# A change to a kernel

A Trainium2 kernel in raw Bass. Each change is traced through the code before it is run; then its result is given, and at the end why.

## The inputs

From the reference program:

~~~python
kernel_name = 'mk_vit_tower_d1_tok_img768_r4_dde462'
~~~

The reference program's inputs, by name, type and shape:

~~~text
x: float32 [2, 3, 64, 64]
L0_tok_ln_gamma: float32 [144]
L0_tok_ln_beta: float32 [144]
L0_tok_W: float32 [144, 192]
L0_tok_b: float32 [192]
L0_attn_W_attn: float32 [192, 576]
L0_attn_b_attn: float32 [576]
L0_attn_W_proj: float32 [192, 192]
L0_attn_b_proj: float32 [192]
L0_ffn_router_w: float32 [192, 4]
L0_ffn_router_b: float32 [4]
L0_ffn_w1: float32 [4, 192, 192]
L0_ffn_b1: float32 [4, 192]
L0_ffn_w2: float32 [4, 192, 192]
L0_ffn_b2: float32 [4, 192]
~~~

## The kernel

This version passes the check below.

~~~python
import concourse.bass as bass
from concourse import mybir
from contextlib import ExitStack
def vit_tower(nc, x, tok_gamma, tok_beta, tok_w, tok_b, w_attn, b_attn, w_proj, b_proj,
              router_w, router_b, w1, b1, w2, b2, out):
    fp32 = mybir.dt.float32
    fp32r = mybir.dt.float32r
    bf16 = mybir.dt.bfloat16
    ALU = mybir.AluOpType
    ACT = mybir.ActivationFunctionType
    AX = mybir.AxisListType
    P = 128
    B, C, IMG, _ = x.shape
    PATCH = 4
    SHIFT = PATCH // 2
    G = IMG // PATCH
    ROWS = C * PATCH
    KINDS = 3
    FK = ROWS * PATCH
    F = KINDS * FK
    FB = F - P
    D = tok_w.shape[1]
    DB = D - P
    S = G * G
    TPB = S // P
    NT = B * TPB
    TOK = B * S
    H = 12
    HS = D // H
    HG = 4
    NG = H // HG
    UNITS = B * NG
    PAIRS = H // 2
    SLOT = 4 * HS
    NE, HID = router_w.shape[1], w1.shape[2]
    NH = NE * HID
    HC = NH // P
    TOK_EPS = 1e-5
    EPS = 1e-5
    SCALE = float(HS) ** -0.5
    MASKED = -1e30
    START = (36,)
    FILL = {"tok_t": (0, 4, 0, 2), "tok": (0, 0, 0, 4), "x2_t": (0, 2)}
    STEADY = {("x2_t", 2): (("x2_t", 2), 1), ("turn", 1): (("max_t", 0), 3), ("scores", 0): (("max_t", 0), 6),
              ("max_t", 0): (("pv", 0), 5), ("turn", 3): (("pv", 0), 5)}
    OFF = float(2 ** 30)
    ctx = ExitStack()
    with ctx:
        def sb(name, shape, dt=fp32):
            return ctx.enter_context(nc.sbuf_tensor(name, shape, dt))
        def sem(name):
            return ctx.enter_context(nc.semaphore(name))
        img = sb("img", [B * G, ROWS, IMG])
        img_up = sb("img_up", [B * G, ROWS, IMG])
        first_up = img_up[0:B, :, :].rearrange("i (c r) w -> i c r w", c=C)
        patches = sb("patches", [B * G, G, F])
        tokens = sb("tokens", [P, NT, F])
        tokw_a = sb("tokw_a", [P, D])
        tokw_b = sb("tokw_b", [FB + 1, D])
        gb_a = sb("gb_a", [P, 2])
        gb_b = sb("gb_b", [FB, 2])
        qkvw = sb("qkvw", [P, 3, 3 * D])
        qkvw_hi = sb("qkvw_hi", [P, 3, 3 * D], fp32r)
        qkvw_lo = sb("qkvw_lo", [P, 2, 3 * D], fp32r)
        rw = sb("rw", [P, 3, NE])
        rw_hi = sb("rw_hi", [P, 3, NE], fp32r)
        rw_lo = sb("rw_lo", [P, 2, NE], fp32r)
        w1_sb = sb("w1_sb", [P, 3, NH])
        w1_hi = sb("w1_hi", [P, 3, NH], fp32r)
        w1_lo = sb("w1_lo", [P, 2, NH], fp32r)
        NB1, NB2 = 3 * D // DB, NH // DB
        bias_in = sb("bias_in", [DB, NB1 + NB2 + 1])
        bias_parts = sb("bias_parts", [DB, 2, NB1 + NB2 + 1], fp32r)
        qkv_bias = sb("qkv_bias", [2, 3 * D], fp32r)
        r_bias = sb("r_bias", [2, NE], fp32r)
        projw = sb("projw", [P, NG, D])
        w2_sb = sb("w2_sb", [P, HC, D])
        b2_sb = sb("b2_sb", [NE, D])
        b2_hi = sb("b2_hi", [NE, D], fp32r)
        b2_lo = sb("b2_lo", [NE, D], fp32r)
        ident = sb("ident", [P, P])
        ident_r = sb("ident_r", [P, P], fp32r)
        ident_b = sb("ident_b", [P, P], bf16)
        later = sb("later", [P, P], bf16)
        head_rows = sb("head_rows", [2 * HG, HG, P], bf16)
        expert_rows = sb("expert_rows", [NE + 2, NH])
        hid_rows = sb("hid_rows", [NE + 2, NH], fp32r)
        ones_r = sb("ones_r", [2, P], fp32r)
        ones = sb("ones", [P, 2 * HS])
        warm = sb("warm", [P, 512], bf16)
        first_act = sb("first_act", [P, 1])
        minus_half = sb("minus_half", [P, TPB])
        first_wins = sb("first_wins", [P, TPB, NE])
        stats = sb("stats", [P, NT, 6])
        mv = sb("mv", [P, NT, 2])
        var_eps = sb("var_eps", [P, NT])
        rstd = sb("rstd", [P, NT])
        xn = sb("xn", [P, NT, D])
        xs = sb("xs", [P, NT, 2, D], fp32r)
        xt = sb("xt", [P, 3, TOK], fp32r)
        ft_a = sb("ft_a", [P, TOK])
        ft_b = sb("ft_b", [FB + 1, TOK])
        h = sb("h", [P, NT, D])
        halves = sb("halves", [P, 2, 2 * H, 4, HS], fp32r)
        qk_t = sb("qk_t", [P, 2 * PAIRS, TOK], fp32r)
        v_aug = sb("v_aug", [P, NT, H, 2 * HS])
        neg_max = sb("neg_max", [P, 2, TPB, HG])
        max_parts = sb("max_parts", [P, 2, TPB, 2, HG], bf16)
        max_t = sb("max_t", [2 * HG, 2, S], bf16)
        probs = sb("probs", [P, 2, HG * (S + P)])
        recip = sb("recip", [P, 2, S])
        ctx_t = sb("ctx_t", [P, B, NG, S])
        best = sb("best", [P, NT])
        tie = sb("tie", [P, NT, NE])
        onehot = sb("onehot", [P, NT, NE])
        onehot_t = sb("onehot_t", [NE, TOK], fp32r)
        others_t = sb("others_t", [NE + 2, TOK], fp32r)
        hidden = sb("hidden", [P, B, HC, S])
        skip = sb("skip", [P, NT, D])
        result = sb("result", [P, NT, D])
        big = [ctx.enter_context(nc.psum_tensor(f"big{i}", [P, 3 * 512], fp32)) for i in range(2)]
        small = [ctx.enter_context(nc.psum_tensor(f"small{i}", [P, 512], fp32)) for i in range(2)]
        ORDER = []
        ORDER += [(stage, int(n)) for stage, n in (use.split() for use in (
            "tok_t 0, tok_t 1, tok 0, tok 1, tok_t 2, tok_t 3, split 0, tok 2, tok 3, x2_t 0,"
            "x2_t 1, split 1, qkv 0, qkv 1, turn 0, x2_t 2, x2_t 3, turn 1,"
            "weights 0, scores 0, scores 1, max_t 0, qkv 2, expo 0, qkv 3, max_t 1, scores 2, turn 2, turn 3, expo 1, pv 0,"
            "max_t 2, scores 3, expo 2, pv 1, max_t 3, scores 4, expo 3, pv 2, max_t 4, scores 5, expo 4,"
            "pv 3, proj 0, max_t 5, expo 5, norm 0, split 2, pv 4, x3_t 0, pv 5, route 0, hidden 0, proj 1, more 0,"
            "onehot_t 0, more 1, mask 0, norm 1, split 3, y 0, x3_t 1, y 1, route 1, hidden 1, onehot_t 1,"
            "more 2, more 3, mask 1, y 2, y 3").split(","))]
        BIG = [use for use in ORDER if use[0] in ("qkv", "turn", "scores", "expo", "x3_t", "hidden")]
        def small_bank(use):
            if use[0] in ("tok_t", "tok", "x2_t", "y"):
                return use[1] % 2
            return int(use[0] == "pv" and use[1] < UNITS - 1)
        SMALL = [[use for use in ORDER if use not in BIG and use[0] not in ("split", "weights", "norm", "more", "mask") and small_bank(use) == w]
                 for w in range(2)]
        def big_use(what):
            n = BIG.index(what)
            return n % 2, n // 2
        def small_use(what):
            w = 0 if what in SMALL[0] else 1
            return w, SMALL[w].index(what)
        img_in, up_in, zero_in = sem("img_in"), sem("up_in"), sem("zero_in")
        first_in = sem("first_in")
        pad_done = sem("pad_done")
        patches_done = sem("patches_done")
        tokens_in = [sem(f"tokens_in{t}") for t in range(NT)]
        tokw_in, qkvw_in, projw_in, rw_in = sem("tokw_in"), sem("qkvw_in"), sem("projw_in"), sem("rw_in")
        w1_in, w2_in = sem("w1_in"), sem("w2_in")
        gb_in = sem("gb_in")
        consts = sem("consts")
        idents = sem("idents")
        ones_set = sem("ones_set")
        stats_done, aggr_done = sem("stats_done"), sem("aggr_done")
        dve_step = sem("dve_step")
        pool_step = sem("pool_step")
        var_done = sem("var_done")
        rstd_done = sem("rstd_done")
        xn_done = sem("xn_done")
        ft_done, x2t_done, x3t_done = sem("ft_done"), sem("x2t_done"), sem("x3t_done")
        hi_done, lo_done = sem("hi_done"), sem("lo_done")
        turned, turned_rest = sem("turned"), sem("turned_rest")
        max_split = sem("max_split")
        maxt_done = sem("maxt_done")
        exp_done = sem("exp_done")
        causal_done = sem("causal_done")
        pv_out = sem("pv_out")
        qk_full = sem("qk_full")
        hidden_full = sem("hidden_full")
        others_set = sem("others_set")
        qkvw_hi_done, qkvw_lo_done = sem("qkvw_hi_done"), sem("qkvw_lo_done")
        weights_hi, weights_lo = sem("weights_hi"), sem("weights_lo")
        bias_loaded, bias_split, bias_rows, hid_set = (sem(n) for n in ("bias_loaded", "bias_split", "bias_rows", "hid_set"))
        bias_zero, bias_hi, hid_b1 = sem("bias_zero"), sem("bias_hi"), sem("hid_b1")
        xhi_done, xlo_done = sem("xhi_done"), sem("xlo_done")
        even_scores, even_shifted = sem("even_scores"), sem("even_shifted")
        onehot_done, onehott_done = sem("onehot_done"), sem("onehott_done")
        hidden_done = sem("hidden_done")
        skip_done = sem("skip_done")
        result_done = sem("result_done")
        out_done = sem("out_done")
        big_full = [sem(f"big_full{i}") for i in range(2)]
        small_full = [sem(f"small_full{i}") for i in range(2)]
        h_in, h_out, logit_in, max_done = sem("h_in"), sem("h_out"), sem("logit_in"), sem("max_done")
        warm_set, recip_done, proj_zero = sem("warm_set"), sem("recip_done"), sem("proj_zero")
        block = ctx.enter_context(nc.Block())
        def cols(t):
            return slice(P * t, P * t + P)
        def regroup(queue, t):
            i0 = B * (G // TPB) * (t % TPB) + t // TPB
            queue.dma_start(tokens[:, t, :],
                            patches[i0:i0 + B * (G // TPB) - 1:B, :, :]).then_inc(tokens_in[t], 16)
        def load_chunks(queue, dst, rows, done, blocks=1):
            for c, p0, r0, r1 in ((0, 0, 0, P), (1, 0, P, D), (1, DB, 0, DB), (2, 0, DB, D)):
                d = dst[p0:p0 + r1 - r0, c, :]
                if blocks > 1:
                    d = d.rearrange("d (e n) -> d e n", e=blocks)
                queue.dma_start(d, rows(slice(r0, r1))).then_inc(done, 16)
        @block.sync
        def _(sp):
            x_rows = x.rearrange("b c (i r) w -> b i c (r w)", r=PATCH)
            for b in range(B):
                sp.dma_start(img[b:B * G:B, :, :].rearrange("i (c r) w -> i c (r w)", c=C),
                             x_rows[b]).then_inc(img_in, 16)
            sp.dma_start(first_up[:, :, SHIFT:PATCH, :], x[:, :, 0:SHIFT, :]).then_inc(first_in, 16)
            planes = tok_w.rearrange("(q c) n -> c q n", c=F // 16)
            sp.dma_start(tokw_a[:], planes[0:P // 16]).then_inc(tokw_in, 16)
            sp.dma_start(tokw_b[0:FB, :], planes[P // 16:]).then_inc(tokw_in, 16)
            sp.wait_ge(patches_done, 4)
            for t in (0, 2):
                regroup(sp, t)
            sp.dma_start(tokw_b[FB:FB + 1, :], tok_b.rearrange("(a n) -> a n", a=1)).then_inc(tokw_in, 16)
            load_chunks(sp, qkvw, lambda r: w_attn[r], qkvw_in)
            sp.wait_ge(bias_split, 1)
            for i in range(2):
                sp.dma_start(qkv_bias[i:i + 1, :].bitcast(fp32), bias_parts[:, i, 0:NB1].bitcast(fp32)).then_inc(bias_rows, 16)
                sp.dma_start(r_bias[i:i + 1, :].bitcast(fp32), bias_parts[0:NE, i, NB1 + NB2:].bitcast(fp32)).then_inc(bias_rows, 16)
            sp.wait_ge(proj_zero, 1)
            heads = w_proj.rearrange("(g j d) n -> j d g n", g=NG, j=HG)
            for j in range(HG):
                sp.dma_start(projw[2 * HS * j:2 * HS * j + HS, :, :], heads[j]).then_inc(projw_in, 16)
            sp.dma_start(projw[HS:HS + 1, 0, :], b_proj.rearrange("(a n) -> a n", a=1)).then_inc(projw_in, 16)
            load_chunks(sp, rw, lambda r: router_w[r], rw_in)
            w1_v = w1.rearrange("e d n -> d e n")
            load_chunks(sp, w1_sb, lambda r: w1_v[r], w1_in, NE)
            sp.dma_start(w2_sb[:], w2.rearrange("e n d -> (e n) d").rearrange("(c p) d -> p c d", p=P))\
                .then_inc(w2_in, 16)
            sp.dma_start(b2_sb[:], b2).then_inc(w2_in, 16)
            sp.wait_ge(hid_set, 1)
            for i in range(2):
                sp.dma_start(hid_rows[NE + i:NE + i + 1, :].bitcast(fp32),
                             bias_parts[:, i, NB1:NB1 + NB2].bitcast(fp32)).then_inc(hid_b1, 16)
            for t in range(NT):
                sp.wait_ge(result_done, t + 1)
                sp.dma_start(out[t // TPB, cols(t % TPB), :], result[:, t, :]).then_inc(out_done, 16)
            sp.wait_ge(out_done, 16 * NT)
        @block.gpsimd
        def _(pool):
            step = [0]
            def link(ins):
                step[0] += 1
                ins.then_inc(pool_step, 1)
                pool.wait_ge(pool_step, step[0])
            link(nc.gpsimd.memset(ident[:], 0.0))
            link(nc.gpsimd.affine_select(out=ident[:], in_=ident[:], compare_op=ALU.not_equal, fill=1.0,
                                         base=0, pattern=[[-1, P]], channel_multiplier=1))
            nc.gpsimd.tensor_copy(ident_b[:], ident[:]).then_inc(idents, 1)
            link(nc.gpsimd.memset(minus_half[:], -0.5))
            link(nc.gpsimd.memset(later[:], 0.0))
            nc.gpsimd.affine_select(out=later[:], in_=later[:], compare_op=ALU.is_ge, fill=MASKED,
                                    base=0, pattern=[[-1, P]], channel_multiplier=1).then_inc(consts, 1)
            nc.gpsimd.memset(ones[:], 1.0).then_inc(consts, 1)
            nc.gpsimd.memset(bias_in[:], 0.0).then_inc(bias_zero, 1)
            pool.wait_ge(bias_zero, 1)
            with nc.allow_non_contiguous_dma(reason="small vectors"):
                pool.dma_start(bias_in[:, 0:NB1], b_attn.rearrange("(p c) -> p c", c=NB1)).then_inc(bias_loaded, 16)
                pool.dma_start(bias_in[:, NB1:NB1 + NB2],
                               b1.rearrange("e n -> (e n)").rearrange("(p c) -> p c", c=NB2)).then_inc(bias_loaded, 16)
                pool.dma_start(bias_in[0:NE, NB1 + NB2:], router_b.rearrange("(p c) -> p c", c=1))\
                    .then_inc(bias_loaded, 16)
            nc.gpsimd.memset(projw[:], 0.0).then_inc(proj_zero, 1)
            link(nc.gpsimd.memset(head_rows[:], 0.0))
            link(nc.gpsimd.affine_select(out=head_rows[:], in_=head_rows[:], compare_op=ALU.not_equal,
                                         fill=1.0, base=0, pattern=[[-1, HG], [0, P]], channel_multiplier=1))
            nc.gpsimd.affine_select(out=head_rows[:], in_=head_rows[:], compare_op=ALU.not_equal,
                                    fill=1.0, base=-HG, pattern=[[-1, HG], [0, P]],
                                    channel_multiplier=1).then_inc(consts, 1)
            pool.wait_ge(patches_done, 4)
            regroup(pool, 3)
            n_rstd = [0]
            def rstds(b):
                n_rstd[0] += 1
                pool.wait_ge(var_done, n_rstd[0])
                s = slice(TPB * b, TPB * b + TPB)
                nc.gpsimd.tensor_tensor(rstd[:, s], var_eps[:, s], minus_half[:], ALU.pow).then_inc(rstd_done, 1)
            def causal(u):
                pool.wait_ge(exp_done, u + 1)
                on = probs[:, u % 2, 0:HG * S].rearrange("p (g q) -> p g q", g=HG)[:, :, 0:P]
                off = probs[:, u % 2, HG * S:].rearrange("p (g q) -> p g q", g=HG)
                for blk in (on, off):
                    nc.gpsimd.affine_select(out=blk, in_=blk, compare_op=ALU.is_ge, fill=0.0, base=0,
                                            pattern=[[0, HG], [1, P]], channel_multiplier=-1)\
                        .then_inc(causal_done, 1)
            def skips(b):
                pool.wait_ge(xn_done, 2 * NT + TPB * b + TPB)
                s = slice(TPB * b, TPB * b + TPB)
                nc.gpsimd.tensor_tensor(skip[:, s, :], h[:, s, :], xn[:, s, 0:D], ALU.add)\
                    .then_inc(skip_done, 1)
            def low_halves(lo, w, hi, c):
                return nc.gpsimd.tensor_tensor(lo[:, c, :], w[:, c, :], hi[:, c, :].bitcast(fp32), ALU.subtract)
            rstds(0)
            rstds(1)
            for stage, n in ORDER:
                if stage == "expo":
                    causal(n)
                if stage == "tok" and n % TPB == TPB - 1:
                    rstds(n // TPB)
                    if n < TPB:
                        for c in range(2):
                            pool.wait_ge(qkvw_hi_done, c + 1)
                            low_halves(qkvw_lo, qkvw, qkvw_hi, c).then_inc(qkvw_lo_done, 1)
                if stage == "qkv" and n == 0:
                    link(nc.gpsimd.memset(expert_rows[:], 0.0))
                    ev = expert_rows[:].rearrange("e (f n) -> e f n", f=NE)
                    nc.gpsimd.affine_select(out=ev, in_=ev, compare_op=ALU.not_equal, fill=OFF, base=0,
                                            pattern=[[-1, NE], [0, HID]], channel_multiplier=1).then_inc(consts, 1)
                    for e in range(NE):
                        link(nc.gpsimd.memset(first_wins[:, :, e:e + 1], float(NE - e)))
                if stage == "weights":
                    pool.wait_ge(weights_hi, 5)
                    for lo, w, hi in ((rw_lo, rw, rw_hi), (w1_lo, w1_sb, w1_hi)):
                        for c in range(2):
                            low_halves(lo, w, hi, c).then_inc(weights_lo, 1)
                    nc.gpsimd.tensor_tensor(b2_lo[:], b2_sb[:], b2_hi[:].bitcast(fp32), ALU.subtract)\
                        .then_inc(weights_lo, 1)
                if stage == "proj":
                    rstds(n)
                    skips(n)
        @block.scalar
        def _(act):
            def affine_in(n, vec):
                planes = vec.rearrange("(q c a) -> c q a", c=F // 16, a=1)
                with nc.allow_non_contiguous_dma(reason="a small vector"):
                    act.dma_start(gb_a[:, n:n + 1], planes[0:P // 16]).then_inc(gb_in, 16)
                    act.dma_start(gb_b[0:FB, n:n + 1], planes[P // 16:]).then_inc(gb_in, 16)
            for b in range(B):
                rows = x[b, :, SHIFT:IMG - SHIFT, :].rearrange("c (i r) w -> i c (r w)", r=PATCH)
                act.dma_start(img_up[B + b:B * G:B, :, :].rearrange("i (c r) w -> i c (r w)", c=C),
                              rows).then_inc(up_in, 16)
            affine_in(0, tok_gamma)
            act.wait_ge(patches_done, 4)
            regroup(act, 1)
            affine_in(1, tok_beta)
            act.wait_ge(warm_set, 1)
            nc.scalar.activation(first_act[:], warm[:, 0:1], ACT.Identity)
            def small_in(what):
                w, n = small_use(what)
                act.wait_ge(small_full[w], n + 1)
                return w
            def tok_turned(t):
                w = small_in(("tok_t", t))
                nc.scalar.activation(ft_a[:, cols(t)], small[w][:, 0:P], ACT.Identity, bias=gb_a[:, 1:2],
                                     scale=gb_a[:, 0:1]).then_inc(ft_done, 1)
                nc.scalar.activation(ft_b[0:FB, cols(t)], small[w][0:FB, P:2 * P], ACT.Identity,
                                     bias=gb_b[:, 1:2], scale=gb_b[:, 0:1]).then_inc(ft_done, 1)
            def turned_copy(t):
                w = small_in(("x2_t", t))
                nc.scalar.activation(xt[:, :, cols(t)], small[w][:, 0:3 * P].rearrange("p (c q) -> p c q", c=3),
                                     ACT.Copy).then_inc(x2t_done, 1)
            def x_high(n):
                for t in range(TPB * (n % B), TPB * (n % B) + TPB):
                    act.wait_ge(xn_done, NT * (1 + n // B) + t + 1)
                    nc.scalar.activation(xs[:, t, 0, :], xn[:, t, :], ACT.Copy).then_inc(xhi_done, 1)
            def split_high(t):
                a, n = big_use(("qkv", t))
                act.wait_ge(qk_full, t + 1)
                if t >= 2:
                    a2, n2 = big_use(("turn", t - 2))
                    act.wait_ge(big_full[a2], n2 + 1)
                q = big[a][:, 0:D].rearrange("p (n d) -> p n d", n=H)
                k = big[a][:, D:2 * D].rearrange("p (n d) -> p n d", n=H)
                nc.scalar.activation(halves[:, t % 2, 0:H, 0:2, :], q.unsqueeze(2).to_broadcast([P, H, 2, HS]),
                                     ACT.Copy).then_inc(hi_done, 1)
                nc.scalar.activation(halves[:, t % 2, H:2 * H, 0:4:2, :],
                                     k.unsqueeze(2).to_broadcast([P, H, 2, HS]), ACT.Copy).then_inc(hi_done, 1)
                act.wait_ge(big_full[a], n + 1)
                v = big[a][:, 512:512 + D].rearrange("p (n d) -> p n d", n=H)
                nc.scalar.activation(v_aug[:, t, :, 0:HS], v, ACT.Copy).then_inc(hi_done, 1)
            def turned_halves(t):
                a, n = big_use(("turn", t))
                act.wait_ge(big_full[a], n + 1)
                nc.scalar.activation(qk_t[:, 0:8, cols(t)],
                                     big[a][:, 0:2 * 512].rearrange("p (n q) -> p n q", n=8),
                                     ACT.Copy).then_inc(turned, 1)
            def max_rows(u):
                w = small_in(("max_t", u))
                if u >= 2:
                    a, n = big_use(("expo", u - 2))
                    act.wait_ge(big_full[a], n + 1)
                src = small[w][0:2 * HG, 0:P].bitcast(bf16)
                nc.scalar.activation(max_t[:, u % 2, :], src, ACT.Copy).then_inc(maxt_done, 1)
            def exps(u):
                a, n = big_use(("expo", u))
                act.wait_ge(big_full[a], n + 1)
                if u >= 2:
                    w, m = small_use(("pv", u - 2))
                    act.wait_ge(small_full[w], m + 1)
                nc.scalar.activation(probs[:, u % 2, :], big[a][:, :], ACT.Exp, scale=SCALE).then_inc(exp_done, 1)
            def gelu(b):
                a, _ = big_use(("hidden", b))
                for c in range(0, HC, 2):
                    act.wait_ge(hidden_full, (HC * b + c) // 2 + 1)
                    nc.scalar.activation(hidden[:, b, c:c + 2, :],
                                         big[a][:, S * c:S * (c + 2)].rearrange("p (c q) -> p c q", c=2),
                                         ACT.Gelu).then_inc(hidden_done, 1)
            act.wait_ge(gb_in, 16 * 4)
            act.wait_ge(ones_set, 2)
            for stage, n in ORDER:
                if stage == "tok_t":
                    tok_turned(n)
                if stage == "tok_t" and n == 1:
                    act.wait_ge(qkvw_in, 16 * 4)
                    for c in range(3):
                        nc.scalar.activation(qkvw_hi[:, c, :], qkvw[:, c, :], ACT.Copy).then_inc(qkvw_hi_done, 1)
                if stage == "weights":
                    act.wait_ge(rw_in, 16 * 4)
                    nc.scalar.activation(rw_hi[:], rw[:], ACT.Copy).then_inc(weights_hi, 1)
                    act.wait_ge(w2_in, 16 * 2)
                    nc.scalar.activation(b2_hi[:], b2_sb[:], ACT.Copy).then_inc(weights_hi, 1)
                    act.wait_ge(w1_in, 16 * 4)
                    for c in range(3):
                        nc.scalar.activation(w1_hi[:, c, :], w1_sb[:, c, :], ACT.Copy).then_inc(weights_hi, 1)
                if stage == "split":
                    x_high(n)
                if stage == "x2_t":
                    turned_copy(n)
                if stage == "qkv":
                    split_high(n)
                if stage == "turn":
                    turned_halves(n)
                if stage == "max_t":
                    max_rows(n)
                if stage == "expo":
                    exps(n)
                if stage == "x3_t":
                    a, m = big_use(("x3_t", n))
                    act.wait_ge(big_full[a], m + 1)
                    for i in range(TPB):
                        nc.scalar.activation(xt[:, :, cols(TPB * n + i)],
                                             big[a][:, 512 * i:512 * i + 3 * P].rearrange("p (c q) -> p c q", c=3),
                                             ACT.Copy).then_inc(x3t_done, 1)
                if stage == "mask":
                    gelu(n)
        @block.vector
        def _(dve):
            step = [0]
            def link(ins):
                step[0] += 1
                ins.then_inc(dve_step, 1)
                dve.wait_ge(dve_step, step[0])
            def small_in(what):
                w, n = small_use(what)
                dve.wait_ge(small_full[w], n + 1)
                return w
            def big_in(what):
                a, n = big_use(what)
                dve.wait_ge(big_full[a], n + 1)
                return a
            nc.vector.memset(warm[:], 0.0).then_inc(warm_set, 1)
            nc.vector.memset(first_up[:, :, 0:SHIFT, :], 0.0).then_inc(zero_in, 1)
            nc.vector.memset(patches[:, 0, 2 * FK:3 * FK], 0.0).then_inc(pad_done, 1)
            nc.vector.memset(ft_b[:], 1.0).then_inc(ones_set, 1)
            dve.wait_ge(idents, 1)
            nc.vector.tensor_copy(ident_r[:], ident[:]).then_inc(idents, 1)
            def patch_view(k, j0=0):
                return patches[:, j0:G, FK * k:FK * k + FK].rearrange("p j (r c) -> p j r c", c=PATCH)
            dve.wait_ge(img_in, 16 * B)
            nc.vector.tensor_copy(patch_view(0), img[:].rearrange("p r (j c) -> p j r c", c=PATCH))\
                .then_inc(patches_done, 1)
            nc.vector.tensor_copy(
                patch_view(2, 1),
                img[:, :, SHIFT:IMG - SHIFT].rearrange("p r (j c) -> p j r c", c=PATCH)).then_inc(patches_done, 1)
            dve.wait_ge(pad_done, 1)
            nc.vector.tensor_copy(patch_view(2)[:, 0, :, SHIFT:PATCH], img[:, :, 0:SHIFT]).then_inc(patches_done, 1)
            dve.wait_ge(up_in, 16 * B)
            dve.wait_ge(first_in, 16)
            dve.wait_ge(zero_in, 1)
            nc.vector.tensor_copy(patch_view(1), img_up[:].rearrange("p r (j c) -> p j r c", c=PATCH))\
                .then_inc(patches_done, 1)
            n_rstd = [0]
            stats_of = [0]
            def variances(b, eps):
                ts = range(TPB * b, TPB * b + TPB)
                stats_of[0] += TPB
                dve.wait_ge(stats_done, stats_of[0])
                for t in ts:
                    nc.vector.bn_aggr(mv[:, t, :], stats[:, t, :]).then_inc(aggr_done, 1)
                dve.wait_ge(aggr_done, stats_of[0])
                nc.vector.tensor_scalar(var_eps[:, ts[0]:ts[-1] + 1], mv[:, ts[0]:ts[-1] + 1, 1], eps, None,
                                        ALU.add).then_inc(var_done, 1)
            def normalise(src, b, width):
                n_rstd[0] += 1
                dve.wait_ge(rstd_done, n_rstd[0])
                for t in range(TPB * b, TPB * b + TPB):
                    nc.vector.tensor_scalar(xn[:, t, 0:width], src[:, t, :], mv[:, t, 0:1], rstd[:, t:t + 1],
                                            ALU.subtract, ALU.mult).then_inc(xn_done, 1)
            def split_low(t):
                a, _ = big_use(("qkv", t))
                dve.wait_ge(hi_done, 3 * t + 2)
                q = big[a][:, 0:D].rearrange("p (n d) -> p n d", n=H)
                k = big[a][:, D:2 * D].rearrange("p (n d) -> p n d", n=H)
                wide = [P, H, 2, HS]
                for x_, rows, slots in ((q, slice(0, H), slice(2, 4)), (k, slice(H, 2 * H), slice(1, 4, 2))):
                    nc.vector.tensor_tensor(
                        halves[:, t % 2, rows, slots, :], x_.unsqueeze(2).to_broadcast(wide),
                        halves[:, t % 2, rows, 0, :].bitcast(fp32).unsqueeze(2).to_broadcast(wide),
                        ALU.subtract).then_inc(lo_done, 1)
            def turned_halves(t):
                a = big_in(("turn", t))
                nc.vector.tensor_copy(qk_t[:, 8:2 * PAIRS, cols(t)],
                                      big[a][:, 2 * 512:3 * 512].rearrange("p (n q) -> p n q", n=4))\
                    .then_inc(turned_rest, 1)
            def maxima(u):
                a = big_in(("scores", u))
                if u >= 2:
                    w, n = small_use(("max_t", u - 2))
                    dve.wait_ge(small_full[w], n + 1)
                p = u % 2
                nc.vector.tensor_reduce(neg_max[:, p, 0, :],
                                        big[a][:, 2 * 512:3 * 512].rearrange("p (g k) -> p g k", g=HG),
                                        AX.X, ALU.max, negate=True).then_inc(max_done, 1)
                nc.vector.tensor_reduce(neg_max[:, p, 1, :],
                                        big[a][:, 0:2 * 512].rearrange("p (g k) -> p g k", g=HG),
                                        AX.X, ALU.max, negate=True).then_inc(max_done, 1)
                dve.wait_ge(max_done, 2 * u + 2)
                link(nc.vector.tensor_copy(max_parts[:, p, :, 0, :], neg_max[:, p, :, :]))
                nc.vector.tensor_tensor(max_parts[:, p, :, 1, :], neg_max[:, p, :, :],
                                        max_parts[:, p, :, 0, :], ALU.subtract).then_inc(max_split, 1)
            def context(u):
                w = small_in(("pv", u))
                nc.vector.reciprocal(recip[:, u % 2, :], small[w][:, S:2 * S]).then_inc(recip_done, 1)
                dve.wait_ge(recip_done, u + 1)
                nc.vector.tensor_tensor(ctx_t[:, u // NG, u % NG, :], small[w][:, 0:S], recip[:, u % 2, :],
                                        ALU.mult).then_inc(pv_out, 1)
            def attention_out(b):
                w = small_in(("proj", b))
                s = slice(TPB * b, TPB * b + TPB)
                nc.vector.tensor_tensor(h[:, s, :], small[w][:, 0:TPB * D].rearrange("p (t d) -> p t d", t=TPB),
                                        h[:, s, :], ALU.add).then_inc(h_out, 1)
                dve.wait_ge(h_out, b + 1)
                for t in (TPB * b, TPB * b + 1):
                    nc.vector.bn_stats(stats[:, t, :], h[:, t, :]).then_inc(stats_done, 1)
            def route(b):
                w = small_in(("route", b))
                s = slice(TPB * b, TPB * b + TPB)
                logit = small[w][:, 0:TPB * NE].rearrange("p (t e) -> p t e", t=TPB)
                top = best[:, s].unsqueeze(2).to_broadcast([P, TPB, NE])
                link(nc.vector.tensor_reduce(best[:, s], logit, AX.X, ALU.max))
                nc.vector.tensor_tensor(tie[:, s, :], logit, top, ALU.is_equal).then_inc(logit_in, 1)
                dve.wait_ge(logit_in, b + 1)
                link(nc.vector.tensor_tensor(tie[:, s, :], tie[:, s, :], first_wins[:], ALU.mult))
                link(nc.vector.tensor_reduce(best[:, s], tie[:, s, :], AX.X, ALU.max))
                nc.vector.tensor_tensor(onehot[:, s, :], tie[:, s, :], top, ALU.is_equal)\
                    .then_inc(onehot_done, 1)
            def onehot_rows(b):
                w = small_in(("onehot_t", b))
                s = slice(S * b, S * b + S)
                dve.wait_ge(others_set, 1)
                nc.vector.tensor_scalar(others_t[0:NE, s], small[w][0:NE, 0:S], 1.0, None,
                                        ALU.subtract).then_inc(onehott_done, 1)
                nc.vector.tensor_copy(onehot_t[:, s], small[w][0:NE, 0:S]).then_inc(onehott_done, 1)
            def last_sum(t):
                w = small_in(("y", t))
                dve.wait_ge(skip_done, t // TPB + 1)
                nc.vector.tensor_tensor(result[:, t, :], small[w][:, 0:D], skip[:, t, :],
                                        ALU.add).then_inc(result_done, 1)
            nc.vector.memset(v_aug[:, :, :, HS:2 * HS], 1.0).then_inc(ones_set, 1)
            dve.wait_ge(bias_loaded, 16 * 3)
            nc.vector.tensor_copy(bias_parts[:, 0, :], bias_in[:]).then_inc(bias_hi, 1)
            dve.wait_ge(bias_hi, 1)
            nc.vector.tensor_tensor(bias_parts[:, 1, :], bias_in[:], bias_parts[:, 0, :].bitcast(fp32),
                                    ALU.subtract).then_inc(bias_split, 1)
            nc.vector.memset(ones_r[:].bitcast(fp32), 1.0).then_inc(ones_set, 1)
            for b in range(B):
                for t in (TPB * b, TPB * b + 1):
                    dve.wait_ge(tokens_in[t], 16)
                    nc.vector.bn_stats(stats[:, t, :], tokens[:, t, :]).then_inc(stats_done, 1)
                variances(b, TOK_EPS)
                normalise(tokens, b, F)
            for stage, n in ORDER:
                if stage == "tok":
                    w = small_in(("tok", n))
                    nc.vector.bn_stats(stats[:, n, :], small[w][:, 0:D]).then_inc(stats_done, 1)
                    nc.vector.tensor_copy(h[:, n, :], small[w][:, 0:D]).then_inc(h_in, 1)
                if stage == "proj":
                    attention_out(n)
                if stage == "tok" and n % TPB == TPB - 1:
                    variances(n // TPB, EPS)
                    dve.wait_ge(h_in, n + 1)
                    normalise(h, n // TPB, D)
                if stage == "proj":
                    variances(n, EPS)
                if stage == "norm":
                    normalise(h, n, D)
                if stage == "split":
                    for t in range(TPB * (n % B), TPB * (n % B) + TPB):
                        dve.wait_ge(xhi_done, NT * (n // B) + t + 1)
                        nc.vector.tensor_tensor(xs[:, t, 1, :], xn[:, t, :], xs[:, t, 0, :].bitcast(fp32),
                                                ALU.subtract).then_inc(xlo_done, 1)
                if stage == "weights":
                    nc.vector.memset(others_t[:].bitcast(fp32), 1.0).then_inc(others_set, 1)
                    dve.wait_ge(consts, 4)
                    nc.vector.tensor_copy(hid_rows[:], expert_rows[:]).then_inc(hid_set, 1)
                if stage == "qkv":
                    split_low(n)
                if stage == "turn":
                    turned_halves(n)
                if stage == "scores":
                    maxima(n)
                if stage == "pv":
                    context(n)
                if stage == "route":
                    route(n)
                if stage == "onehot_t":
                    onehot_rows(n)
                if stage == "y":
                    last_sum(n)
        @block.tensor
        def _(pe):
            def read_by(what):
                stage, n = what
                return {
                    "tok_t": (ft_done, 2 * n + 2), "tok": (h_in, n + 1), "x2_t": (x2t_done, n + 1),
                    "qkv": (lo_done, 2 * n + 2), "turn": (turned, n + 1),
                    "scores": (max_done, 2 * n + 2), "max_t": (maxt_done, n + 1),
                    "expo": (exp_done, n + 1), "pv": (pv_out, n + 1),
                    "proj": (h_out, n + 1),
                    "x3_t": (x3t_done, 2 * n + 2), "route": (logit_in, n + 1),
                    "onehot_t": (onehott_done, 2 * n + 2), "hidden": (hidden_done, HC // 2 * (n + 1)),
                    "y": (result_done, n + 1),
                }[stage]
            def ready(what):
                w, n = small_use(what)
                if n:
                    pe.wait_ge(*read_by(SMALL[w][n - 1]))
                return w
            def big_ready(what):
                a, n = big_use(what)
                if n:
                    last = BIG[2 * (n - 1) + a]
                    pe.wait_ge(*read_by(last))
                    if last[0] == "qkv":
                        pe.wait_ge(hi_done, 3 * last[1] + 3)
                    if last[0] == "turn":
                        pe.wait_ge(turned_rest, last[1] + 1)
                return a
            def mm(o, l, r, start=True, stop=True, **k):
                return nc.tensor.matmul(o, l, r, start=start, stop=stop, **k)
            def turn_tokens(t):
                w = ready(("tok_t", t))
                nc.tensor.transpose(small[w][:, 0:P], xn[:, t, 0:P], ident[:])
                nc.tensor.transpose(small[w][0:FB, P:2 * P], xn[:, t, P:F], ident[:]).then_inc(small_full[w], 1)
            def turn_rows(o, t):
                rows = xs[:, t, :, :].rearrange("p s d -> p (s d)")
                for c in range(3):
                    last = nc.tensor.transpose(o[:, P * c:P * c + P].bitcast(fp32r), rows[:, P * c:P * c + P],
                                               ident_r[:])
                return last
            def products(c0, c1, w_hi, w_lo):
                return [(k, w[:, k, c0:c1]) for k, w in ((0, w_hi), (0, w_lo), (1, w_hi), (1, w_lo), (2, w_hi))]
            def rows_out(what, xa, xb, wa, wb, width):
                w = ready(what)
                t = what[1]
                mm(small[w][:, 0:width], xa[:, cols(t)], wa, stop=False)
                mm(small[w][:, 0:width], xb[:, cols(t)], wb, start=False).then_inc(small_full[w], 1)
            def qkv(t):
                a = big_ready(("qkv", t))
                pe.wait_ge(x2t_done, t + 1)
                for o, c0, c1 in ((0, 0, 2 * D), (512, 2 * D, 3 * D)):
                    mm(big[a][:, o:o + c1 - c0], ones_r[:], qkv_bias[:, c0:c1], stop=False)
                    for k, w in products(c0, c1, qkvw_hi, qkvw_lo):
                        last = mm(big[a][:, o:o + c1 - c0], xt[:, k, cols(t)], w, start=False,
                                  stop=(k == 2))
                    if o == 0:
                        last.then_inc(qk_full, 1)
                last.then_inc(big_full[a], 1)
            def turn_halves(t):
                a = big_ready(("turn", t))
                pe.wait_ge(lo_done, 2 * t + 2)
                pe.wait_ge(hi_done, 3 * t + 3)
                for n in range(2 * PAIRS):
                    last = nc.tensor.transpose(
                        big[a][:, P * n:P * n + P].bitcast(fp32r),
                        halves[:, t % 2, 2 * n:2 * n + 2, :, :].rearrange("p n s d -> p (n s d)"), ident_r[:])
                last.then_inc(big_full[a], 1)
            def qk(hd, which, b, c0, c1):
                r = SLOT * (hd % 2)
                return qk_t[r:r + SLOT, PAIRS * which + hd // 2, S * b + c0:S * b + c1]
            def scores(u):
                a = big_ready(("scores", u))
                b, g = u // NG, u % NG
                areas = [(big[a][:, 0:512].rearrange("p (g k) -> p g k", g=2), S, P),
                         (big[a][:, 512:1024].rearrange("p (g k) -> p g k", g=2), S, P),
                         (big[a][:, 1024:1536].rearrange("p (g k) -> p g k", g=HG), P, 0)]
                for area, width, q0 in areas:
                    mm(area[:, :, width - P:width], ident_b[:],
                       later[:].unsqueeze(1).to_broadcast([P, 512 // width, P]), skip_group_check=True)
                for n, k0, odd in ((2, 0, 0), (0, 0, 0), (1, 0, 1), (2, 2, 1)):
                    area, width, q0 = areas[n]
                    if (n, odd) == (2, 1):
                        pe.wait_ge(even_scores, u + 1)
                    for j in range(2):
                        hd = HG * g + 2 * j + odd
                        last = mm(area[:, k0 + j, :], qk(hd, 0, b, q0, q0 + P), qk(hd, 1, b, 0, width),
                                  start=False, skip_group_check=True)
                    if (n, odd) == (2, 0):
                        last.then_inc(even_scores, 1)
                last.then_inc(big_full[a], 1)
            def max_rows(u):
                w = ready(("max_t", u))
                pe.wait_ge(max_split, u + 1)
                for i in range(TPB):
                    last = nc.tensor.transpose(
                        small[w][0:2 * HG, 64 * i:64 * i + 64].bitcast(bf16),
                        max_parts[:, u % 2, i, :, :].rearrange("p s g -> p (s g)"), ident_b[:])
                last.then_inc(small_full[w], 1)
            def shifted_scores(u):
                a = big_ready(("expo", u))
                b, g = u // NG, u % NG
                pe.wait_ge(maxt_done, u + 1)
                def place(j, k0):
                    c = (512 * (j % 2) + S * (j // 2)) if k0 == 0 else 1024 + P * (2 * (j % 2) + j // 2)
                    return big[a][:, c:c + S - k0]
                for k0 in (0, P):
                    for j in (0, 2, 1, 3):
                        first = j < 2 if k0 == 0 else j == 0
                        mm(place(j, k0), head_rows[:, 2 * (j % 2) + j // 2, :], max_t[:, u % 2, k0:S], start=first,
                           skip_group_check=True)
                for k0, js in ((P, (0, 2)), (0, (0, 2)), (0, (1, 3)), (P, (1, 3))):
                    if (k0, js[0]) == (P, 1):
                        pe.wait_ge(even_shifted, u + 1)
                    for j in js:
                        hd = HG * g + j
                        last = mm(place(j, k0), qk(hd, 1, b, k0, k0 + P), qk(hd, 0, b, k0, S),
                                  start=False, skip_group_check=True)
                    if (k0, js[0]) == (P, 0):
                        last.then_inc(even_shifted, 1)
                last.then_inc(big_full[a], 1)
            def values(u):
                w = ready(("pv", u))
                b, g = u // NG, u % NG
                for of_ones in (0, 1):
                    for k, (o, q0) in enumerate(((0, 0), (HG * S, P))):
                        if not of_ones:
                            pe.wait_ge(causal_done, 2 * u + k + 1)
                        for j in range(HG):
                            n = 2 * (j % 2) + j // 2
                            pr = probs[:, u % 2, o + (S - q0) * n:o + (S - q0) * (n + 1)]
                            v = ones[:] if of_ones else v_aug[:, TPB * b + k, HG * g + j, :]
                            last = mm(small[w][32 * j:32 * j + 32, S * of_ones + q0:S * of_ones + S], v, pr,
                                      start=(k == 0), stop=(k == 1), skip_group_check=True)
                last.then_inc(small_full[w], 1)
            def project(b):
                w = ready(("proj", b))
                pe.wait_ge(pv_out, NG * (b + 1))
                for i in range(TPB):
                    for g in range(NG):
                        last = mm(small[w][:, D * i:D * i + D], ctx_t[:, b, g, cols(i)], projw[:, g, :],
                                  start=(g == 0), stop=(g == NG - 1))
                last.then_inc(small_full[w], 1)
            def hidden_in(b, chunks):
                a, _ = big_use(("hidden", b))
                s = slice(S * b, S * b + S)
                for c in chunks:
                    o = big[a][:, S * c:S * c + S]
                    for n, (k, w) in enumerate(products(P * c, P * c + P, w1_hi, w1_lo)):
                        mm(o, w, xt[:, k, s], start=(c % 2 == 0 and n == 0), skip_group_check=True)
            def mask_experts(b):
                a, _ = big_use(("hidden", b))
                pe.wait_ge(onehott_done, 2 * b + 1)
                s = slice(S * b, S * b + S)
                for c in range(HC):
                    last = mm(big[a][:, S * c:S * c + S], hid_rows[:, P * c:P * c + P], others_t[:, s],
                              start=False, skip_group_check=True)
                    if c % 2:
                        last.then_inc(hidden_full, 1)
            def experts_out(t):
                w = ready(("y", t))
                b = t // TPB
                pe.wait_ge(onehott_done, 2 * b + 2)
                mm(small[w][:, 0:D], onehot_t[:, cols(t)], b2_hi[:], stop=False)
                mm(small[w][:, 0:D], onehot_t[:, cols(t)], b2_lo[:], start=False, stop=False)
                for c in range(HC):
                    if c % 2 == 0:
                        pe.wait_ge(hidden_done, (HC * b + c) // 2 + 1)
                    last = mm(small[w][:, 0:D], hidden[:, b, c, cols(t % TPB)], w2_sb[:, c, :],
                              start=False, stop=(c == HC - 1))
                last.then_inc(small_full[w], 1)
            def keep_warm(n):
                for i in range(n):
                    mm(big[1][:, 0:512], warm[:, 0:P], warm[:])
            pe.wait_ge(warm_set, 1)
            keep_warm(START[0])
            pe.wait_ge(idents, 2)
            pe.wait_ge(ones_set, 2)
            for stage, n in ORDER:
                if (stage, n) in STEADY:
                    use, count = STEADY[stage, n]
                    w = ready(use)
                    for i in range(count):
                        mm(small[w][:, :], warm[:, 0:P], warm[:])
                if stage == "tok_t":
                    pe.wait_ge(xn_done, n + 1)
                    turn_tokens(n)
                    keep_warm(FILL["tok_t"][n])
                if stage == "tok":
                    pe.wait_ge(tokw_in, 16 * 3)
                    pe.wait_ge(ft_done, 2 * n + 2)
                    rows_out(("tok", n), ft_a, ft_b, tokw_a[:], tokw_b[:], D)
                    keep_warm(FILL["tok"][n])
                if stage == "x2_t":
                    w = ready(("x2_t", n))
                    pe.wait_ge(xlo_done, n + 1)
                    turn_rows(small[w], n).then_inc(small_full[w], 1)
                    if n < TPB:
                        keep_warm(FILL["x2_t"][n])
                if stage == "qkv":
                    pe.wait_ge(qkvw_hi_done, 3)
                    pe.wait_ge(qkvw_lo_done, 2)
                    pe.wait_ge(bias_rows, 16 * 4)
                    qkv(n)
                if stage == "turn":
                    turn_halves(n)
                if stage == "scores":
                    pe.wait_ge(consts, 4)
                    pe.wait_ge(ones_set, 3)
                    pe.wait_ge(turned, TPB * (n // NG + 1))
                    pe.wait_ge(turned_rest, TPB * (n // NG + 1))
                    scores(n)
                if stage == "max_t":
                    max_rows(n)
                if stage == "expo":
                    shifted_scores(n)
                if stage == "pv":
                    values(n)
                if stage == "proj":
                    pe.wait_ge(projw_in, 16 * (HG + 1))
                    project(n)
                if stage == "x3_t":
                    a = big_ready(("x3_t", n))
                    pe.wait_ge(xlo_done, NT + TPB * (n + 1))
                    turn_rows(big[a], TPB * n)
                    turn_rows(big[a][:, 512:], TPB * n + 1).then_inc(big_full[a], 1)
                if stage == "route":
                    w = ready(("route", n))
                    pe.wait_ge(weights_lo, 2)
                    pe.wait_ge(x3t_done, 2 * n + 2)
                    for i in range(TPB):
                        o = small[w][:, NE * i:NE * i + NE]
                        mm(o, ones_r[:], r_bias[:], stop=False)
                        for k, rws in products(0, NE, rw_hi, rw_lo):
                            last = mm(o, xt[:, k, cols(TPB * n + i)], rws, start=False, stop=(k == 2))
                    last.then_inc(small_full[w], 1)
                if stage == "onehot_t":
                    w = ready(("onehot_t", n))
                    pe.wait_ge(onehot_done, n + 1)
                    for i in range(TPB):
                        last = nc.tensor.transpose(small[w][0:NE, P * i:P * i + P], onehot[:, TPB * n + i, :],
                                                   ident[:])
                    last.then_inc(small_full[w], 1)
                if stage == "hidden":
                    pe.wait_ge(weights_lo, 4)
                    big_ready(("hidden", n))
                    hidden_in(n, (0, 1))
                if stage == "more":
                    c = 2 + 2 * (n % 2)
                    hidden_in(n // 2, (c, c + 1))
                if stage == "mask":
                    pe.wait_ge(hid_b1, 16 * 2)
                    mask_experts(n)
                if stage == "y":
                    pe.wait_ge(w2_in, 16 * 2)
                    pe.wait_ge(weights_lo, 5)
                    experts_out(n)
_INS = ['x', 'L0_tok_ln_gamma', 'L0_tok_ln_beta', 'L0_tok_W', 'L0_tok_b', 'L0_attn_W_attn', 'L0_attn_b_attn',
        'L0_attn_W_proj', 'L0_attn_b_proj', 'L0_ffn_router_w', 'L0_ffn_router_b', 'L0_ffn_w1', 'L0_ffn_b1',
        'L0_ffn_w2', 'L0_ffn_b2']
def kernel(**inputs):
    import numpy as _np
    import concourse.bacc as _bacc
    from concourse import mybir as _mybir
    from concourse.bass_utils import run_bass_kernel_spmd as _run
    nc = _bacc.Bacc("TRN2", target_bir_lowering=False, num_devices=1)
    arrays, args = {}, []
    for name in _INS:
        a = _np.ascontiguousarray(inputs[name])
        arrays[f"in_{name}_dram"] = a
        args.append(nc.dram_tensor(f"in_{name}_dram", a.shape, _mybir.dt.from_np(a.dtype), kind="ExternalInput").ap())
    out = nc.dram_tensor("out_dram", (2, 256, 192), _mybir.dt.float32, kind="ExternalOutput").ap()
    vit_tower(nc, *args, out)
    r = _run(nc, [arrays], core_ids=[0])
    return r.results[0]["out_dram"]
~~~

## The check

Each version is built for the chip and then run in the instruction-level simulator with its race detector on. The run must end, and the outputs must be finite and agree with the reference within bounds. A version can fail by a data race, a semaphore race, a deadlock, NaN or inf, wrong values, a read of memory that it has not written, or a refusal by the build. The simulator fills memory that was never written with NaN and refuses most reads of bytes that still belong to an earlier tile.

## Change 1, to the kernel above

~~~diff
--- before.py
+++ after.py
@@ -126,8 +126,8 @@
             "x2_t 1, split 1, qkv 0, qkv 1, turn 0, x2_t 2, x2_t 3, turn 1,"
             "weights 0, scores 0, scores 1, max_t 0, qkv 2, expo 0, qkv 3, max_t 1, scores 2, turn 2, turn 3, expo 1, pv 0,"
             "max_t 2, scores 3, expo 2, pv 1, max_t 3, scores 4, expo 3, pv 2, max_t 4, scores 5, expo 4,"
-            "pv 3, proj 0, max_t 5, expo 5, norm 0, split 2, pv 4, x3_t 0, pv 5, route 0, hidden 0, proj 1, more 0,"
-            "onehot_t 0, more 1, mask 0, norm 1, split 3, y 0, x3_t 1, y 1, route 1, hidden 1, onehot_t 1,"
+            "pv 3, max_t 5, proj 0, expo 5, norm 0, split 2, pv 4, x3_t 0, pv 5, hidden 0, more 0, proj 1, route 0,"
+            "more 1, onehot_t 0, mask 0, norm 1, split 3, y 0, x3_t 1, y 1, route 1, hidden 1, onehot_t 1,"
             "more 2, more 3, mask 1, y 2, y 3").split(","))]
         BIG = [use for use in ORDER if use[0] in ("qkv", "turn", "scores", "expo", "x3_t", "hidden")]
         def small_bank(use):
~~~

### Trace

1. The hunk alters only the `ORDER` list.
 - `max_t 5` moves ahead of `proj 0`. This touches `small[0]`, `maxt_done` and `h_out`.
 - `hidden 0` and `more 0` move ahead of `proj 1` and `route 0`. This touches `big[1]`, `xt`, `w1_hi`/`w1_lo` and `x3t_done`.
 - `proj 1` moves ahead of `route 0`, and `more 1` ahead of `onehot_t 0`. These touch `small[0]`, `logit_in`, `h_out` and `big[1]`.
 - `BIG` and `SMALL` are derived from the list, so their indices must be recomputed.

2. `max_t 5` before `proj 0`: does a cycle form? The `SMALL[0]` tail is now max_t 4, max_t 5, proj 0, pv 5, proj 1, route 0, onehot_t 0, y 0.
 - PE at max_t 5 waits `maxt_done` 5 and `max_split` 6. DVE gives the latter in `maxima(5)`, at scores 5, before pv 3.
 - PE at proj 0 waits `maxt_done` 6. ACT runs `exps(4)`, then `max_rows(5)`, which needs `small_full[0]` and the `big_full` of expo 3. PE has issued both sources by then.
 - proj 0 also needs `pv_out` 3, long since requested. No cycle forms, and bank `small[0]` is released by its reader.

3. Pool around proj 0: `rstds(0)`, then `skips(0)`, which waits `xn_done` 2*4+0+2 = 10 from `norm 0`, then `causal(5)`. DVE reaches norm 0 after `attention_out(0)` and `variances`, neither of which needs expo 5. PE's pv 5 waits `causal_done` 11 and 12, which therefore arrive. This closes on DVE's queue order.

4. proj 1 and route 0:
 - PE at proj 1 waits `pv_out` 6, both as release of pv 5 and in `project(1)`. DVE follows the same list, context(5) and then `attention_out(1)`, giving `h_out` 2.
 - route 0 waits `read_by(proj 1)` = (`h_out`, 2). onehot_t 0 waits `logit_in` 1, whose DVE instruction follows the linked `best` reduction.
 - Both engines see the same order, so the `small_full[0]` counts agree.

5. `BIG` by index: qkv 0, qkv 1, turn 0, turn 1, scores 0, scores 1, qkv 2, expo 0, qkv 3, scores 2, turn 2, turn 3, expo 1, scores 3, expo 2, scores 4, expo 3, scores 5, expo 4 (18), expo 5 (19), x3_t 0 (20), hidden 0 (21), x3_t 1 (22), hidden 1 (23). No relative order changed. x3_t 0 sits in `big[0]` and hidden 0 in `big[1]`, whose predecessor is expo 5.

6. What orders hidden 0's operands? `hidden_in(0, (0, 1))` reads `xt[:, k, s]` with s = 0:256. ACT writes those bytes at x3_t 0, in two activations each with `.then_inc(x3t_done, 1)`, after `big_full[0]`. The hidden stage waits only `pe.wait_ge(weights_lo, 4)` and `big_ready(("hidden", n))`, which is (`exp_done`, 6). The wait `pe.wait_ge(x3t_done, 2 * n + 2)` exists only in the route stage. Formerly route 0 stood before hidden 0 on PE and covered it; now route 0 comes after hidden 0, more 0 and proj 1.

7. Could an earlier PE wait imply `x3t_done` 2?
 - Between x3_t 0 and hidden 0, PE runs only pv 5, with `h_out` 1 and `causal_done` 11 and 12.
 - `causal(5)` depends on `exp_done` 6, and ACT issues `exps(5)` before its x3_t 0 copies. That gives no edge from the copies.
 - `exp_done` 6 also precedes the copies. `weights_lo` 4 traces back to the weights stage, far earlier.
 - PE's own transposes for x3_t 0 come before the copies, so queue order on PE says nothing about ACT's completion.

 Nothing orders the ACT writes of `xt[:, :, 0:256]` with the matmuls of hidden 0 and more 0.

8. What would the matmuls read? `xt` still holds the values from x2_t 0 and 1, so it is written memory, not NaN. An early read would use stale activations and spoil the hidden layer. The missing order itself is the fault that the detector sees, whatever the timing.

9. Remaining places:
 - `more 1` follows route 0, whose `x3t_done` wait covers it.
 - `more 0` starts with c = 2, so `start=(c % 2 == 0 and n == 0)` clears the bank of chunks 2 and 3 only. Each pair of 256-column chunks fills one 2 KiB bank, so this is sound.
 - mask 0 waits `onehott_done` 1 after onehot_t 0, which DVE also reaches after route.
 - hidden 1 still follows route 1, which waits `x3t_done` 4.

10. Weighing: the slot counts and progress hold, and no operand is newly illegal. The certain fault is that hidden 0 and more 0 read `xt` on PE with no order against the ACT copies counted by `x3t_done`. It is met before any output comparison, so the forecast is a data race on SBUF; wrong values would be only its later consequence.

Verdict before the run: it fails with a data race (chance of passing: 3 in 100).

### Result

The version failed with a data race.

~~~text
RaceCondition: Single-core race (core 0)
READ(xt) without proper synchronization with prior op WRITE(xt) which is Activation instruction #63, but this READ is only synchronized with Activation instructions through #62.
Prior Instruction I-310 : ACT Activation wait:S[big_full0]>=11 out=[dt.float32r@xt_set:[[1536, 128], [512, 3], [1, 128]]] in=[dt.float32@big0_set:[[1536, 128], [1, 384]], 0, 1, 0] func=ActivationFunctionType.Copy  update:S[x3t_done]++1
Current Instruction I-1222 :  PE Matmult wait:S[exp_done]>=6 out=[dt.float32@big1_set:[[1536, 128], [1, 256]]] in=[dt.float32r@xt_set:[[1536, 128], [1, 256]], dt.float32r@w1_hi_set:[[2304, 128], [1, 128]]] start_tensor_calc=True stop_tensor_calc=True tile_size=(128, 128) tile_position=(0, 0) 
~~~

## Trying a fix

Step 6 found this. I-310, waiting `big_full0` >= 11, is ACT's first `x3_t 0` copy, instruction #63. I-1222, waiting `exp_done` >= 6, is PE's first `hidden 0` matmul, ordered only through #62. The `hidden` stage must wait for both copies itself, which also covers `more 0`.

~~~diff
--- before.py
+++ after.py
@@ -853,4 +853,5 @@
                 if stage == "hidden":
                     pe.wait_ge(weights_lo, 4)
+                    pe.wait_ge(x3t_done, 2 * n + 2)
                     big_ready(("hidden", n))
                     hidden_in(n, (0, 1))
~~~

PE now waits for `x3t_done` 2 before `hidden 0` and 4 before `hidden 1`, so every read of `xt` follows its copies. ACT needs only `big_full[0]` 11, which PE signals earlier at `x3_t 0`, so no deadlock forms. The increments for `x3_t 1` come after PE's first wait. The reordered uses of `small[0]` still chain through `maxt_done`, `h_out`, `pv_out` and `logit_in`. A second fault hidden behind the first is the remaining risk, and it looks small. Chance of passing: 94 in 100.

The patched version passed the check.

The run confirms that the added wait cures the race, and the new order stays whole; the patched version was not run on a chip. Only an overlap that was never safe is given up. For `hidden 1` the wait repeats route 1's. The forecast's "ACT needs only `big_full[0]` 11" holds for `hidden 0` alone: PE signals that count after `xlo_done` 6, so `exps(5)` and `x_high(2)` are already past. For `hidden 1` ACT needs `big_full[0]` 12, which PE signals at `x3_t 1`, before that wait.

## Why change 1 failed

In the passing kernel, route 0's `pe.wait_ge(x3t_done, 2 * n + 2)` preceded `hidden 0` on the same in-order PE stream and covered it.

The deciding rule comes from the architecture page of the Trainium skill: engines run in parallel and are ordered only by semaphores. On a chip PE may read the older x2_t values, so harm is possible there (not run).

The trace in hindsight. Steps 6 and 7 decided it, and they hold.

Step 1 is false in "`hidden 0` and `more 0` move ahead of `proj 1` and `route 0`": `hidden 0` already stood ahead of `proj 1`, and moved only ahead of `route 0`. Of `more 0` the sentence is true. Step 2's tail of `SMALL[0]` stops short: `route 1`, `onehot_t 1` and `y 2` follow `y 0`, in the same order as before the change.

The patched version keeps the new order and passes, so it settles in the simulator that the progress doubts of steps 2 to 4 were harmless. The stale values of step 8 remain not run.

To carry over. When a stage list that drives several engines is reordered, check for each stage that reads a shared buffer, moved or not, whether its producer wait sits in its own branch or only in a stage that used to come earlier on the same engine.
